# A change to a kernel

A Trainium2 kernel in Tile. Each change is traced through the code before it is run; then its result is given, and at the end why.

## The inputs

From the reference program:

~~~python
kernel_name = 'mk_perceiver_d2_seqx_r4_ae4c87'
~~~

The reference program's inputs, by name, type and shape:

~~~text
x: float32 [32, 64, 256]
ctx_1024: float32 [32, 256, 256]
mask_1x1xSxS2_ik1: int32 [1, 1, 64, 256]
L0_xattn_ln1_g: float32 [256]
L0_xattn_ln1_b: float32 [256]
L0_xattn_ln2_g: float32 [256]
L0_xattn_ln2_b: float32 [256]
L0_xattn_Wq: float32 [256, 1024]
L0_xattn_Wkv: float32 [256, 2048]
L0_xattn_Wo: float32 [1024, 256]
L0_attn_Wq: float32 [256, 256]
L0_attn_bq: float32 [256]
L0_attn_Wk: float32 [256, 256]
L0_attn_bk: float32 [256]
L0_attn_Wv: float32 [256, 256]
L0_attn_bv: float32 [256]
L0_attn_gamma: float32 [256]
L0_attn_beta: float32 [256]
L0_ffn_w_gate: int32 [768, 256]
L0_ffn_w_up: int32 [768, 256]
L0_ffn_w_down: int32 [256, 768]
L1_xattn_Wq: float32 [256, 256]
L1_xattn_bq: float32 [256]
L1_xattn_Wk: float32 [256, 256]
L1_xattn_bk: float32 [256]
L1_xattn_Wv: float32 [256, 256]
L1_xattn_bv: float32 [256]
L1_xattn_Wo: float32 [256, 256]
L1_xattn_bo: float32 [256]
L1_attn_ln_w: float32 [256]
L1_attn_ln_b: float32 [256]
L1_attn_Wi: float32 [64, 256]
L1_attn_bi: float32 [64]
L1_attn_Wf: float32 [64, 256]
L1_attn_bf: float32 [64]
L1_attn_Wz: float32 [64, 256]
L1_attn_bz: float32 [64]
L1_attn_Wo: float32 [64, 256]
L1_attn_bo: float32 [64]
L1_attn_Wp: float32 [256, 64]
L1_attn_bp: float32 [256]
L1_ffn_Wr: float32 [256, 8]
L1_ffn_br: float32 [8]
L1_ffn_W1: float32 [8, 256, 1024]
L1_ffn_b1: float32 [8, 1024]
L1_ffn_W2: float32 [8, 1024, 256]
L1_ffn_b2: float32 [8, 256]
~~~

## The kernel

This version passes the check below. Parts that the changes do not touch are left out, as marked.

~~~python
from contextlib import ExitStack
import concourse.bass as bass
import concourse.tile as tile
from concourse import mybir
from concourse.masks import make_identity
from concourse._compat import with_exitstack
F32 = mybir.dt.float32
I32 = mybir.dt.int32
AF = mybir.ActivationFunctionType
ALU = mybir.AluOpType
AX = mybir.AxisListType
P = 128
B, S, D = 32, 64, 256
S2 = 256
NT = B * S
NTILE = NT // P
KD = D // P
EPS = 1e-5
PP = {}
for _n, _w in (
    ("ln1_g", 2), ("ln1_b", 2), ("ln2_g", 2), ("ln2_b", 2), ("a_bq", 2), ("x_bq", 2), ("x_bk", 2),
    ("s_lnw", 2), ("s_lnb", 2), ("s_bi", 1), ("s_bf", 1), ("s_bz", 1), ("s_bo", 1), ("b1", 64),
):
    PP[_n] = (sum(w for _, w in PP.values()), _w)
NPP = sum(w for _, w in PP.values())
ROWS = {}
# ... lines 27 to 30 left out
NROWS = sum(w for _, w in ROWS.values())
@with_exitstack
def kernel_body(ctx: ExitStack, tc: tile.TileContext, d: dict, out: bass.AP):
    nc = tc.nc
    const = ctx.enter_context(tc.tile_pool(name="const", bufs=1))
    small = ctx.enter_context(tc.tile_pool(name="small", bufs=2))
    psum = ctx.enter_context(tc.tile_pool(name="psum", bufs=2, space=bass.MemoryType.PSUM))
    def ps_mm(shape, name):
        return psum.tile(shape, F32, tag="mm", bufs=3, name=name)
    def ps_s(shape, name):
        return psum.tile(shape, F32, tag="s", bufs=2, name=name)
    def ps_pt(shape, name):
        return psum.tile(shape, F32, tag="pt", bufs=2, name=name)
    def ps_o(shape, name):
        return psum.tile(shape, F32, tag="o", bufs=1, name=name)
    turn = [0]
    def evac(o, i):
        turn[0] += 1
        if turn[0] % 2:
            nc.scalar.copy(o, i)
        else:
            nc.vector.tensor_copy(o, i)
    x = []
    for t in range(NTILE):
        xt = const.tile([P, D], F32, tag=f"x{t}", name=f"x{t}")
        nc.sync.dma_start(out=xt, in_=d["x"][t * P : (t + 1) * P, :])
        x.append(xt)
    pp = const.tile([P, NPP], F32, tag="pp", name="pp")
    nc.scalar.dma_start(out=pp, in_=d["pp"])
    rows = const.tile([P, NROWS], F32, tag="rows", name="rows")
    nc.gpsimd.dma_start(out=rows, in_=d["rows"].to_broadcast([P, NROWS]))
    def ppv(name, j=0):
        at = PP[name][0] + j
        return pp[:, at : at + 1]
    def row(name):
        at, w = ROWS[name]
        return rows[:, at : at + w]
    ident = const.tile([P, P], F32, tag="ident", name="ident")
    make_identity(nc, ident)
    headind = const.tile([P, 8], F32, tag="headind", name="headind")
    bd = const.tile([P, P], F32, tag="bd", name="bd")
    for t_, pat in ((headind, [[-16, 8]]), (bd, [[-16, 8], [0, 16]])):
        nc.gpsimd.memset(t_, 1.0)
        nc.gpsimd.affine_select(
            out=t_, in_=t_, compare_op=ALU.is_ge, fill=0.0, base=0, pattern=pat, channel_multiplier=1
        )
        neg = [[-s_, n_] for s_, n_ in pat]
        nc.gpsimd.affine_select(
            out=t_, in_=t_, compare_op=ALU.is_ge, fill=0.0, base=15, pattern=neg, channel_multiplier=-1
        )
    hm = const.tile([P, 2], F32, tag="hm", name="hm")
    nc.vector.tensor_reduce(hm, headind.rearrange("p (j i) -> p i j", i=2), AX.X, ALU.add)
    nc.vector.tensor_scalar(hm, hm, -0.25, None, ALU.mult)
    def ln_stats(srcs, name):
        n = len(srcs)
        st = small.tile([P, n, 6], F32, tag=f"st{n}", name=f"st_{name}")
        mv = small.tile([P, n, 2], F32, tag=f"mv{n}", name=f"mv_{name}")
        for i, s_ in enumerate(srcs):
            nc.vector.bn_stats(st[:, i, :], s_)
            nc.vector.bn_aggr(mv[:, i, :], st[:, i, :])
        ve = small.tile([P, n], F32, tag=f"ve{n}", name=f"ve_{name}")
        nc.vector.tensor_scalar(ve, mv[:, :, 1], EPS, None, ALU.add)
        r = small.tile([P, n], F32, tag=f"r{n}", name=f"r_{name}")
        nc.scalar.activation(r, ve, AF.Sqrt)
        nc.vector.reciprocal(r, r)
        t_ = small.tile([P, n], F32, tag=f"t{n}", name=f"t_{name}")
        nc.vector.tensor_tensor(t_, r, r, ALU.mult)
        nc.vector.tensor_tensor(t_, t_, ve, ALU.mult)
        nc.vector.tensor_scalar(t_, t_, -0.5, 1.5, ALU.mult, ALU.add)
        nc.vector.tensor_tensor(r, r, t_, ALU.mult)
        return mv, r
    def ln_apply(o, src, mv, r, i):
        nc.vector.tensor_scalar(o, src, mv[:, i, 0:1], r[:, i : i + 1], ALU.subtract, ALU.mult)
    def transposed(dst, srcs, name, g=None, b=None):
        n = len(srcs)
        for kd in range(KD):
            pst = ps_pt([P, n * P], f"tr_{name}_{kd}")
            for i, s_ in enumerate(srcs):
                nc.tensor.transpose(pst[:, i * P : (i + 1) * P], s_[:, kd * P : (kd + 1) * P], ident)
            if g is None:
                evac(dst[:, kd, :], pst)
            else:
                nc.vector.tensor_scalar(dst[:, kd, :], pst, ppv(g, kd), ppv(b, kd), ALU.mult, ALU.add)
    def load(name, shape, src, pool, eng=None, dt=F32):
        t_ = pool.tile(shape, dt, tag=name, name=name)
        (eng or nc.sync).dma_start(out=t_, in_=src)
        return t_
    G = 4
    with ExitStack() as s1:
        w = s1.enter_context(tc.tile_pool(name="s1w", bufs=1))
        p2 = s1.enter_context(tc.tile_pool(name="s1p2", bufs=2))
        p3 = s1.enter_context(tc.tile_pool(name="s1p3", bufs=3))
        wq = w.tile([P, KD, 1024], F32, tag="wq", name="wq")
        nc.scalar.dma_start(out=wq, in_=d["l0x_wq"].rearrange("(k p) n -> p k n", p=P))
        wkv = w.tile([P, KD, 2048], F32, tag="wkv", name="wkv")
        nc.scalar.dma_start(out=wkv, in_=d["l0x_wkv"].rearrange("(k p) n -> p k n", p=P))
        wo = w.tile([P, 8, D], F32, tag="wo", name="wo")
        nc.gpsimd.dma_start(out=wo, in_=d["l0x_wo"].rearrange("(k p) n -> p k n", p=P))
        qbd = []
        for i in range(2):
            q_ = w.tile([P, G, 8, P], F32, tag=f"qbd{i}", name=f"qbd{i}")
            nc.gpsimd.memset(q_, 0.0)
            qbd.append(q_)
        a_wq = load("a_wq", [P, KD, D], d["a_wq"].rearrange("(k p) n -> p k n", p=P), const, nc.gpsimd)
        a_wkv = load("a_wkv", [P, KD, 2 * D], d["a_wkv"].rearrange("(k p) n -> p k n", p=P), const, nc.gpsimd)
        latT = []
        mv, r = ln_stats(x, "x0")
        as_ = []
        for t in range(NTILE):
            a = w.tile([P, D], F32, tag=f"a{t}", name=f"a_{t}")
            ln_apply(a, x[t], mv, r, t)
            as_.append(a)
        mv, r = ln_stats(as_, "a0")
        for t in range(NTILE):
            ln_apply(as_[t], as_[t], mv, r, t)
        for g in range(B // G):
            lt = p2.tile([P, KD, G * S], F32, tag="latT", name=f"latT{g}")
            transposed(lt, as_[2 * g : 2 * g + 2], f"lat{g}", "ln2_g", "ln2_b")
            qb = qbd[g % 2]
            for j2 in range(4):
                pq = ps_mm([P, 2, G, S], f"pq{g}_{j2}")
                for jj in range(2):
                    for kd in range(KD):
                        nc.tensor.matmul(
                            pq[:, jj].rearrange("p b q -> p (b q)"),
                            wq[:, kd, (2 * j2 + jj) * P : (2 * j2 + jj + 1) * P],
                            lt[:, kd, :],
                            start=(kd == 0),
                            stop=(kd == KD - 1),
                        )
                for i in range(2):
                    h_ = slice(64 * i, 64 * i + 64)
                    for jj in range(2):
                        nc.scalar.mul(qb[h_, :, 2 * j2 + jj, 64 * i : 64 * i + 64], pq[h_, jj], 0.125)
            cx = p2.tile([P, 2 * G, D], F32, tag="cx", name=f"cx{g}")
            for b in range(G):
                nc.sync.dma_start(
                    out=cx[:, 2 * b : 2 * b + 2, :],
                    in_=d["ctx"][(g * G + b) * S2 : (g * G + b + 1) * S2, :].rearrange("(t p) d -> p t d", p=P),
                )
            mvc, rc = ln_stats([cx[:, i, :] for i in range(2 * G)], f"c{g}")
            for i in range(2 * G):
                ln_apply(cx[:, i, :], cx[:, i, :], mvc, rc, i)
            vl = oT = None
            for b in range(G):
                par = b % 2
                nm = f"{g}_{b}"
                cT = p2.tile([P, KD, S2], F32, tag="cT", name=f"cT{nm}")
                transposed(cT, [cx[:, 2 * b, :], cx[:, 2 * b + 1, :]], f"c{nm}", "ln1_g", "ln1_b")
                lc, cc = (0, S) if par == 0 else (S2, 0)
                kT = p2.tile([P, 8, S + S2], F32, tag="kT", name=f"kT{nm}")
                for j in range(8):
                    pk = ps_mm([P, S + S2], f"pk{nm}_{j}")
                    for c0, n, src in ((cc, S2, cT), (lc, S, lt[:, :, b * S : (b + 1) * S])):
                        for kd in range(KD):
                            nc.tensor.matmul(
                                pk[:, c0 : c0 + n],
                                wkv[:, kd, j * P : (j + 1) * P],
                                src[:, kd, :],
                                start=(kd == 0),
                                stop=(kd == KD - 1),
                            )
                    evac(kT[:, j, :], pk)
                v = p2.tile([P, 2, 1024], F32, tag="v", name=f"v{nm}")
                todo = [(v[:, k], cT[:, :, k * P : (k + 1) * P]) for k in range(2)]
                if par == 0:
                    vl = p2.tile([P, 1024], F32, tag="vl", name=f"vl{nm}")
                    oT = p2.tile([P, 8, P], F32, tag="oT", name=f"oT{nm}")
                    todo.append((vl, lt[:, :, b * S : b * S + P]))
                for n, (dst, src) in enumerate(todo):
                    for h2 in range(2):
                        pv = ps_mm([P, 512], f"pv{nm}_{n}_{h2}")
                        for kd in range(KD):
                            nc.tensor.matmul(
                                pv,
                                src[:, kd, :],
                                wkv[:, kd, 1024 + 512 * h2 : 1024 + 512 * (h2 + 1)],
                                start=(kd == 0),
                                stop=(kd == KD - 1),
                            )
                        evac(dst[:, 512 * h2 : 512 * (h2 + 1)], pv)
                po = ps_o([P, 8, S], f"po{nm}")
                lr = slice(64 * par, 64 * par + 64)
                for j in range(8):
                    sc = ps_s([P, S + S2], f"sc{nm}_{j}")
                    nc.tensor.matmul(sc, qb[:, b, j, :], kT[:, j, :], start=True, stop=True)
                    nmax = p3.tile([P, 1], F32, tag="nmax", name=f"nmax{nm}_{j}")
                    nc.vector.tensor_reduce(nmax, sc, AX.X, ALU.max, negate=True)
                    pr = p3.tile([P, S + S2], F32, tag="pr", name=f"pr{nm}_{j}")
                    sm = p3.tile([P, 1], F32, tag="sm", name=f"sm{nm}_{j}")
                    nc.scalar.activation(pr, sc, AF.Exp, bias=nmax, accum_out=sm)
                    nc.vector.reciprocal(sm, sm)
                    nc.vector.tensor_scalar(pr, pr, sm, None, ALU.mult)
                    pT_ps = ps_pt([P, 3, P], f"pTp{nm}_{j}")
                    for n, c0 in enumerate((cc, cc + P, 0 if par == 0 else S + S2 - P)):
                        nc.tensor.transpose(pT_ps[:, n, :], pr[:, c0 : c0 + P], ident)
                    pT = p3.tile([P, 3, P], F32, tag="pT", name=f"pT{nm}_{j}")
                    evac(pT, pT_ps)
                    for i in range(2):
                        hd = slice(j * P + 64 * i, j * P + 64 * i + 64)
                        q_ = slice(64 * i, 64 * i + 64)
                        o_ = po[q_, j, :]
                        nc.tensor.matmul(o_, v[:, 0, hd], pT[:, 0, q_], start=True, stop=False)
                        nc.tensor.matmul(o_, v[:, 1, hd], pT[:, 1, q_], start=False, stop=False)
                        nc.tensor.matmul(o_, vl[lr, hd], pT[lr, 2, q_], start=False, stop=True)
                evac(oT[:, :, 64 * par : 64 * par + 64], po)
                if par == 1:
                    t = (g * G + b) // 2
                    pw = ps_mm([P, D], f"pw{nm}")
                    for j in range(8):
                        nc.tensor.matmul(pw, oT[:, j, :], wo[:, j, :], start=(j == 0), stop=(j == 7))
                    nc.vector.tensor_tensor(x[t], pw, x[t], ALU.add)
    lw = ctx.enter_context(tc.tile_pool(name="lw", bufs=1))
    mw = ctx.enter_context(tc.tile_pool(name="mw", bufs=2))
    f_w = {}
    for name, c, n_ in (("f_wg", KD, 768), ("f_wu", KD, 768), ("f_wd", 6, D)):
        f_w[name] = lw.tile([P, c, n_], F32, tag=name, name=name)
    x_wq, x_wk, x_wv, x_wo = (
        load(n, [P, 2, D], d[n].rearrange("(k p) n -> p k n", p=P), lw) for n in ("x_wq", "x_wk", "x_wv", "x_wo")
    )
    s_w = load("s_w", [P, KD, D], d["s_w"].rearrange("(k p) n -> p k n", p=P), lw)
    s_wp = load("s_wp", [P, D], d["s_wp"], lw)
    m_wr = load("m_wr", [P, KD, 8], d["m_wr"].rearrange("(k p) n -> p k n", p=P), lw)
    m_b2 = load("m_b2", [8, D], d["m_b2"], lw)
    def load_expert(e):
        w1 = mw.tile([P, KD, 1024], F32, tag="w1", name=f"w1_{e}")
        nc.sync.dma_start(out=w1, in_=d["m_w1"][e].rearrange("(k p) n -> p k n", p=P))
        w2 = mw.tile([P, 8, D], F32, tag="w2", name=f"w2_{e}")
        nc.sync.dma_start(out=w2, in_=d["m_w2"][e].rearrange("(k p) n -> p k n", p=P))
        return w1, w2
    def normed(pool, g, name):
        src = x[4 * g : 4 * g + 4]
        mv, r = ln_stats(src, f"{name}{g}")
        xn = []
        for i in range(4):
            n_ = pool.tile([P, D], F32, tag=f"xn{i}", name=f"xn_{name}{g}_{i}")
            ln_apply(n_, src[i], mv, r, i)
            xn.append(n_)
        return xn
    with ExitStack() as s2:
        p1 = s2.enter_context(tc.tile_pool(name="s2p1", bufs=1))
        p2 = s2.enter_context(tc.tile_pool(name="s2p2", bufs=2))
        p3 = s2.enter_context(tc.tile_pool(name="s2p3", bufs=3))
        for name in ("f_wg", "f_wu", "f_wd"):
            dst = f_w[name]
            raw = load(f"{name}_i", [P, dst.shape[1], dst.shape[2]],
                       d[name].rearrange("(k p) n -> p k n", p=P), p1, nc.gpsimd, I32)
            for k in range(dst.shape[1]):
                nc.vector.tensor_scalar(dst[:, k, :], raw[:, k, :], 1.0 / 127.0, None, ALU.mult)
        for g in range(4):
            xn = normed(p2, g, "la")
            xT = p2.tile([P, KD, 512], F32, tag="xT", name=f"xT_la{g}")
            transposed(xT, xn, f"la{g}")
            qT = p2.tile([P, KD, 512], F32, tag="qT", name=f"qT{g}")
            for c in range(2):
                pq = ps_mm([P, 512], f"laq{g}_{c}")
                for kd in range(KD):
                    nc.tensor.matmul(
                        pq, a_wq[:, kd, c * P : (c + 1) * P], xT[:, kd, :], start=(kd == 0), stop=(kd == KD - 1)
                    )
                nc.scalar.activation(qT[:, c, :], pq, AF.Relu, bias=ppv("a_bq", c))
            ys = []
            for t in range(4):
                nm = f"{g}_{t}"
                tk = slice(t * P, (t + 1) * P)
                pkv = ps_mm([P, 512], f"lakv{nm}")
                for kd in range(KD):
                    nc.tensor.matmul(pkv, xT[:, kd, tk], a_wkv[:, kd, :], start=(kd == 0), stop=(kd == KD - 1))
                k_ = p3.tile([P, D], F32, tag="lak", name=f"lak{nm}")
                nc.vector.tensor_tensor(k_, pkv[:, 0:D], row("a_bk"), ALU.add)
                nc.scalar.activation(k_, k_, AF.Relu)
                v_ = p3.tile([P, 2, P + 1], F32, tag="lav", name=f"lav{nm}")
                nc.gpsimd.memset(v_[:, :, P : P + 1], 1.0)
                nc.vector.tensor_tensor(
                    v_[:, :, 0:P],
# ... lines 306 to 308 left out
                )
                pc = ps_o([P, 2, P + 8], f"lac{nm}")
                for i in range(2):
                    r_ = slice(64 * i, 64 * i + 64)
                    pk = ps_s([P, 2, P + 1], f"lakvs{nm}_{i}")
                    for c in range(2):
                        nc.tensor.matmul(
                            pk[:, c, :], k_[r_, c * P : (c + 1) * P], v_[r_, c, :], start=True, stop=True
                        )
                    kvb = p3.tile([P, 2, P + 8], F32, tag="kvb", name=f"kvb{nm}_{i}")
                    nc.vector.tensor_tensor(
                        kvb[:, :, 0:P], pk[:, :, 0:P], bd.unsqueeze(1).to_broadcast([P, 2, P]), ALU.mult
                    )
                    nc.vector.tensor_tensor(
                        kvb[:, :, P : P + 8],
                        pk[:, :, P : P + 1].to_broadcast([P, 2, 8]),
                        headind.unsqueeze(1).to_broadcast([P, 2, 8]),
                        ALU.mult,
                    )
                    for c in range(2):
                        nc.tensor.matmul(
                            pc[r_, c, :],
                            qT[:, c, t * P + 64 * i : t * P + 64 * i + 64],
                            kvb[:, c, :],
                            start=True,
                            stop=True,
                        )
                den = p3.tile([P, 2, 8], F32, tag="laden", name=f"laden{nm}")
                nc.vector.tensor_scalar(den, pc[:, :, P : P + 8], 1e-6, None, ALU.max)
                nc.vector.reciprocal(den, den)
                y = p2.tile([P, D], F32, tag=f"y{t}", name=f"y{nm}")
                for c in range(2):
                    nc.vector.tensor_tensor(
                        y[:, c * P : (c + 1) * P].rearrange("p (h e) -> p h e", h=8),
                        pc[:, c, 0:P].rearrange("p (h e) -> p h e", h=8),
                        den[:, c, :].unsqueeze(2).to_broadcast([P, 8, 16]),
                        ALU.mult,
                    )
                nc.gpsimd.tensor_tensor(y, y, xn[t], ALU.add)
                ys.append(y)
            mv, r = ln_stats(ys, f"lay{g}")
            for t in range(4):
                y = ys[t]
                ln_apply(y, y, mv, r, t)
                nc.gpsimd.tensor_tensor(y, y, row("gamma"), ALU.mult)
                nc.gpsimd.tensor_tensor(y, y, row("beta"), ALU.add)
                nc.vector.tensor_tensor(x[4 * g + t], x[4 * g + t], y, ALU.add)
        for g in range(4):
            xn = normed(p2, g, "ff")
            xT = p2.tile([P, KD, 512], F32, tag="xT", name=f"xT_ff{g}")
            transposed(xT, xn, f"ff{g}")
            hT = p2.tile([P, 6, 512], F32, tag="ffh", name=f"ffh{g}")
            for f in range(6):
                pg = ps_mm([P, 512], f"ffg{g}_{f}")
                pu = ps_s([P, 512], f"ffu{g}_{f}")
                for dst, wt in ((pg, f_w["f_wg"]), (pu, f_w["f_wu"])):
                    for kd in range(KD):
                        nc.tensor.matmul(
                            dst, wt[:, kd, f * P : (f + 1) * P], xT[:, kd, :], start=(kd == 0), stop=(kd == KD - 1)
                        )
                sg = p3.tile([P, 512], F32, tag="sg", name=f"sg{g}_{f}")
                nc.scalar.activation(sg, pg, AF.Silu)
                nc.vector.tensor_tensor(hT[:, f, :], pu, sg, ALU.mult)
            for t in range(4):
                pd = ps_mm([P, D], f"ffd{g}_{t}")
                for f in range(6):
                    nc.tensor.matmul(
# ... lines 376 to 378 left out
    with ExitStack() as s4:
        p1 = s4.enter_context(tc.tile_pool(name="s4p1", bufs=1))
        p2 = s4.enter_context(tc.tile_pool(name="s4p2", bufs=2))
        p3 = s4.enter_context(tc.tile_pool(name="s4p3", bufs=3))
        mi = p1.tile([P, S2], I32, tag="mi", name="mi")
        for i in range(2):
            nc.sync.dma_start(out=mi[64 * i : 64 * i + 64, :], in_=d["mask"])
        mb = p1.tile([P, S2], F32, tag="mb", name="mb")
        nc.vector.tensor_scalar(mb, mi, 0.0, 1e20, ALU.is_equal, ALU.mult)
        for g in range(4):
            xn = normed(p2, g, "xa")
            xT = p2.tile([P, KD, 512], F32, tag="xT", name=f"xT_xa{g}")
            transposed(xT, xn, f"xa{g}")
            q = p2.tile([P, 2, 8, 2, S], F32, tag="q", name=f"xq{g}")
            for c in range(2):
                pq = ps_mm([P, 512], f"xaq{g}_{c}")
                for kd in range(KD):
                    nc.tensor.matmul(
                        pq, x_wq[:, kd, c * P : (c + 1) * P], xT[:, kd, :], start=(kd == 0), stop=(kd == KD - 1)
                    )
                for i in range(2):
# ... lines 400 to 407 left out
            for bp in range(4):
                t = 4 * g + bp
                cT = p2.tile([P, KD, 512], F32, tag="xcT", name=f"xcT{t}")
                nc.sync.dma_start(out=cT, in_=d["ctxT"][t])
                kT = p2.tile([P, 2, 512], F32, tag="xkT", name=f"xkT{t}")
# ... lines 413 to 419 left out
                oT = p2.tile([P, 2, 2, S], F32, tag="xoT", name=f"xoT{t}")
                for b2 in range(2):
                    nm = f"{t}_{b2}"
                    b8 = 2 * bp + b2
                    v = p2.tile([P, 2, D], F32, tag="xv", name=f"xv{nm}")
# ... lines 425 to 437 left out
                    sm = p3.tile([P, 8], F32, tag="xsm", name=f"xsm{nm}")
                    for n in range(8):
# ... lines 440 to 450 left out
                        ne = p3.tile([P, S2], F32, tag="xne", name=f"xne{nm}_{n}")
                        nmax = p3.tile([P, 1], F32, tag="xnm", name=f"xnm{nm}_{n}")
                        nc.vector.tensor_tensor_reduce(ne, sc, mb, 1.0, 3.0e38, ALU.add, ALU.min, nmax)
                        pr = p3.tile([P, S2], F32, tag="xpr", name=f"xpr{nm}_{n}")
# ... lines 455 to 458 left out
                        pT = p3.tile([P, 2, P], F32, tag="xpT", name=f"xpT{nm}_{n}")
# ... lines 460 to 469 left out
                    o = p3.tile([P, 8, 16], F32, tag="xo", name=f"xo{nm}")
# ... lines 471 to 490 left out
    NB = B // 2
    with ExitStack() as s5:
        p1 = s5.enter_context(tc.tile_pool(name="s5p1", bufs=1))
        p2 = s5.enter_context(tc.tile_pool(name="s5p2", bufs=2))
        xTs = []
        for g in range(4):
# ... lines 497 to 500 left out
            xT = p1.tile([P, KD, 512], F32, tag=f"slT{g}", name=f"slT{g}")
            transposed(xT, xn, f"sl{g}", "s_lnw", "s_lnb")
            xTs.append(xT)
        def gate_tile(name):
            return p1.tile([P, NB, S + 1], F32, tag=name, name=name)
        li, lf, m, fs, iz, c_ = (gate_tile(n) for n in ("g_li", "g_lf", "g_m", "g_fs", "g_iz", "g_c"))
        z = p1.tile([P, NB, S], F32, tag="g_z", name="g_z")
        o = p1.tile([P, NB, S], F32, tag="g_o", name="g_o")
        tmp = p1.tile([P, NB, S], F32, tag="g_tmp", name="g_tmp")
        for t_, val in ((li, 0.0), (lf, -1e30), (fs, 0.0), (iz, 0.0)):
            nc.vector.memset(t_[:, :, 0:1], val)
        for n, bias in enumerate(("s_bi", "s_bf", "s_bz", "s_bo")):
            for gg in range(2):
# ... lines 514 to 529 left out
                else:
                    nc.scalar.activation((z, o)[n - 2][:, bs, :], pgv, (AF.Tanh, AF.Sigmoid)[n - 2], bias=ppv(bias))
        def flat(t_):
            return t_.rearrange("p b s -> p (b s)")
        nc.vector.tensor_tensor_scan(flat(m), flat(lf), flat(li), 0.0, ALU.add, ALU.max)
# ... lines 535 to 537 left out
        tmp2 = p1.tile([P, NB, S], F32, tag="g_tmp2", name="g_tmp2")
# ... lines 539 to 542 left out
        hT = p1.tile([P, NB, S], F32, tag="g_h", name="g_h")
# ... lines 544 to 554 left out
    E = 8
    with ExitStack() as s6:
        p1 = s6.enter_context(tc.tile_pool(name="s6p1", bufs=1))
        p2 = s6.enter_context(tc.tile_pool(name="s6p2", bufs=2))
        xTs = []
        lg = ps_o([P, NTILE, E], "lg")
        for g in range(4):
            xn = normed(p2, g, "me")
            xT = p1.tile([P, KD, 512], F32, tag=f"meT{g}", name=f"meT{g}")
# ... lines 564 to 574 left out
        def te(name):
            return p1.tile([P, NTILE, E], F32, tag=name, name=name)
        def t1(name):
            return p1.tile([P, NTILE, 1], F32, tag=name, name=name)
        def spread(t_):
            return t_.to_broadcast([P, NTILE, E])
        xs, df, pw_ = te("xs"), te("df"), te("pw")
# ... lines 582 to 587 left out
        nc.vector.tensor_tensor(dm, dm, lo, ALU.subtract)
        def mass(at, dst):
            nc.vector.tensor_tensor(df, xs, spread(at), ALU.subtract)
            nc.vector.scalar_tensor_tensor(pw_, df, 0.0, df, ALU.max, ALU.mult)
            nc.vector.tensor_reduce(dst, pw_, AX.X, ALU.add)
        mass(lo, flo)
        nc.vector.tensor_scalar(flo, flo, -1.0, None, ALU.add)
        for _ in range(25):
# ... lines 596 to 606 left out
        for e in range(E):
            w1, w2 = load_expert(e)
            for g in range(4):
                hT = p2.tile([P, 8, 512], F32, tag="meh", name=f"meh{e}_{g}")
# ... lines 611 to 617 left out
                for t in range(4):
                    t16 = 4 * g + t
                    if e == 0:
                        pgt = ps_pt([E, P], f"pgt{t16}")
                        nc.tensor.matmul(pgt, gate[:, t16, :], ident, start=True, stop=True)
                        gT = p2.tile([E, P], F32, tag="gT", name=f"gT{t16}")
# ... lines 624 to 635 left out
                    if e == E - 1:
                        nc.sync.dma_start(out=out[t16 * P : (t16 + 1) * P, :], in_=x[t16])
def _laid_out(i):
    import numpy as np
    def cols(v):
        return v.reshape(-1, P).T
    def twice(v):
        return np.concatenate([v, v]).reshape(P, 1)
    ctx = i["ctx_1024"].reshape(B, S2, D)
# ... lines 645 to 673 left out
def kernel(**inputs):
# ... lines 675 to 679 left out
    for name, a in _laid_out({k: np.asarray(v) for k, v in inputs.items()}).items():
        a = np.ascontiguousarray(a)
        arrays[f"in_{name}"] = a
        args[name] = nc.dram_tensor(f"in_{name}", a.shape, mybir.dt.from_np(a.dtype), kind="ExternalInput").ap()
    out = nc.dram_tensor("out", (NT, D), F32, kind="ExternalOutput").ap()
# ... lines 685 to 689 left out
~~~

## The check

Each version is built for the chip and then run in the instruction-level simulator with its race detector on. The run must end, and the outputs must be finite and agree with the reference within bounds. A version can fail by a data race, a semaphore race, a deadlock, NaN or inf, wrong values, a read of memory that it has not written, or a refusal by the build. The simulator fills memory that was never written with NaN and refuses most reads of bytes that still belong to an earlier tile. Tile gives a tile its slot at its first write; tiles of one tag take their slots in the order in which the code first writes them, while other ready work may be reordered; a deadlock over slots is found when the kernel is built.

## Change 1, to the kernel above

~~~diff
--- before.py
+++ after.py
@@ -34,15 +34,19 @@
     nc = tc.nc
     const = ctx.enter_context(tc.tile_pool(name="const", bufs=1))
     small = ctx.enter_context(tc.tile_pool(name="small", bufs=2))
-    psum = ctx.enter_context(tc.tile_pool(name="psum", bufs=2, space=bass.MemoryType.PSUM))
+    psum_scope = ctx.enter_context(ExitStack())
+    psum_now = [None]
+    n_bufs = {}
+    def ps(tag, shape, name):
+        return psum_now[0].tile(shape, F32, tag=tag, bufs=n_bufs[tag], name=name)
     def ps_mm(shape, name):
-        return psum.tile(shape, F32, tag="mm", bufs=3, name=name)
+        return ps("mm", shape, name)
     def ps_s(shape, name):
-        return psum.tile(shape, F32, tag="s", bufs=2, name=name)
+        return ps("s", shape, name)
     def ps_pt(shape, name):
-        return psum.tile(shape, F32, tag="pt", bufs=2, name=name)
+        return ps("pt", shape, name)
     def ps_o(shape, name):
-        return psum.tile(shape, F32, tag="o", bufs=1, name=name)
+        return ps("o", shape, name)
     turn = [0]
     def evac(o, i):
         turn[0] += 1
@@ -81,6 +85,8 @@
     hm = const.tile([P, 2], F32, tag="hm", name="hm")
     nc.vector.tensor_reduce(hm, headind.rearrange("p (j i) -> p i j", i=2), AX.X, ALU.add)
     nc.vector.tensor_scalar(hm, hm, -0.25, None, ALU.mult)
+    mhalf = const.tile([P, 16], F32, tag="mhalf", name="mhalf")
+    nc.gpsimd.memset(mhalf, -0.5)
     def ln_stats(srcs, name):
         n = len(srcs)
         st = small.tile([P, n, 6], F32, tag=f"st{n}", name=f"st_{name}")
@@ -91,8 +97,7 @@
         ve = small.tile([P, n], F32, tag=f"ve{n}", name=f"ve_{name}")
         nc.vector.tensor_scalar(ve, mv[:, :, 1], EPS, None, ALU.add)
         r = small.tile([P, n], F32, tag=f"r{n}", name=f"r_{name}")
-        nc.scalar.activation(r, ve, AF.Sqrt)
-        nc.vector.reciprocal(r, r)
+        nc.gpsimd.tensor_tensor(r, ve, mhalf[:, 0:n], ALU.pow)
         t_ = small.tile([P, n], F32, tag=f"t{n}", name=f"t_{name}")
         nc.vector.tensor_tensor(t_, r, r, ALU.mult)
         nc.vector.tensor_tensor(t_, t_, ve, ALU.mult)
@@ -116,130 +121,193 @@
         (eng or nc.sync).dma_start(out=t_, in_=src)
         return t_
     G = 4
+    SK = S2 + S
+    a_wq = load("a_wq", [P, KD, D], d["a_wq"].rearrange("(k p) n -> p k n", p=P), const, nc.gpsimd)
+    a_wkv = load("a_wkv", [P, KD, 2 * D], d["a_wkv"].rearrange("(k p) n -> p k n", p=P), const, nc.gpsimd)
     with ExitStack() as s1:
         w = s1.enter_context(tc.tile_pool(name="s1w", bufs=1))
         p2 = s1.enter_context(tc.tile_pool(name="s1p2", bufs=2))
         p3 = s1.enter_context(tc.tile_pool(name="s1p3", bufs=3))
+        psum_now[0] = s1.enter_context(tc.tile_pool(name="s1ps", bufs=1, space=bass.MemoryType.PSUM))
+        n_bufs.update(mm=2, s=2, pt=2, u=2)
         wq = w.tile([P, KD, 1024], F32, tag="wq", name="wq")
         nc.scalar.dma_start(out=wq, in_=d["l0x_wq"].rearrange("(k p) n -> p k n", p=P))
-        wkv = w.tile([P, KD, 2048], F32, tag="wkv", name="wkv")
-        nc.scalar.dma_start(out=wkv, in_=d["l0x_wkv"].rearrange("(k p) n -> p k n", p=P))
+        wk = w.tile([P, KD, 1024], F32, tag="wk", name="wk")
+        nc.scalar.dma_start(out=wk, in_=d["l0x_wkv"][:, 0:1024].rearrange("(k p) n -> p k n", p=P))
+        wv = w.tile([P, KD, 1024], F32, tag="wv", name="wv")
+        nc.scalar.dma_start(out=wv, in_=d["l0x_wkv"][:, 1024:2048].rearrange("(k p) n -> p k n", p=P))
         wo = w.tile([P, 8, D], F32, tag="wo", name="wo")
         nc.gpsimd.dma_start(out=wo, in_=d["l0x_wo"].rearrange("(k p) n -> p k n", p=P))
-        qbd = []
-        for i in range(2):
-            q_ = w.tile([P, G, 8, P], F32, tag=f"qbd{i}", name=f"qbd{i}")
-            nc.gpsimd.memset(q_, 0.0)
-            qbd.append(q_)
-        a_wq = load("a_wq", [P, KD, D], d["a_wq"].rearrange("(k p) n -> p k n", p=P), const, nc.gpsimd)
-        a_wkv = load("a_wkv", [P, KD, 2 * D], d["a_wkv"].rearrange("(k p) n -> p k n", p=P), const, nc.gpsimd)
-        latT = []
-        mv, r = ln_stats(x, "x0")
-        as_ = []
-        for t in range(NTILE):
-            a = w.tile([P, D], F32, tag=f"a{t}", name=f"a_{t}")
-            ln_apply(a, x[t], mv, r, t)
-            as_.append(a)
-        mv, r = ln_stats(as_, "a0")
-        for t in range(NTILE):
-            ln_apply(as_[t], as_[t], mv, r, t)
+        gb = w.tile([P, 4, KD, P], F32, tag="gb", name="gb")
+        for n, name in enumerate(("ln1_g", "ln1_b", "ln2_g", "ln2_b")):
+            pst = ps_pt([P, KD, P], f"gbp{n}")
+            for kd in range(KD):
+                col = p2.tile([P, P], F32, tag="gbcol", name=f"gbcol{n}_{kd}")
+                nc.vector.tensor_copy(col, ppv(name, kd).to_broadcast([P, P]))
+                nc.tensor.transpose(pst[:, kd, :], col, ident)
+            evac(gb[:, n], pst)
+        def affine(ap, n, width):
+            for k, op in ((n, ALU.mult), (n + 1, ALU.add)):
+                r_ = gb[:, k].rearrange("p k f -> p (k f)").unsqueeze(1).to_broadcast([P, width, D])
+                nc.gpsimd.tensor_tensor(ap, ap, r_, op)
+        wkT = w.tile([P, 8, D], F32, tag="wkT", name="wkT")
+        for j2 in range(4):
+            pst = ps_pt([P, 4, P], f"wkTp{j2}")
+            for jj in range(2):
+                for kd in range(KD):
+                    j = 2 * j2 + jj
+                    nc.tensor.transpose(pst[:, 2 * jj + kd, :], wk[:, kd, j * P : (j + 1) * P], ident)
+            evac(wkT[:, 2 * j2 : 2 * j2 + 2].rearrange("p j f -> p (j f)"), pst.rearrange("p a f -> p (a f)"))
         for g in range(B // G):
+            mv, r = ln_stats(x[2 * g : 2 * g + 2], f"x0_{g}")
+            la = p2.tile([P, 2, D], F32, tag="la", name=f"la{g}")
+            for i in range(2):
+                ln_apply(la[:, i, :], x[2 * g + i], mv, r, i)
+            mv, r = ln_stats([la[:, i, :] for i in range(2)], f"a0_{g}")
+            for i in range(2):
+                ln_apply(la[:, i, :], la[:, i, :], mv, r, i)
+            affine(la, 2, 2)
+            ls = p2.tile([P, 2, D], F32, tag="ls", name=f"ls{g}")
+            nc.sync.dma_start(out=ls[0:64], in_=la[64:128])
+            nc.sync.dma_start(out=ls[64:128], in_=la[0:64])
             lt = p2.tile([P, KD, G * S], F32, tag="latT", name=f"latT{g}")
-            transposed(lt, as_[2 * g : 2 * g + 2], f"lat{g}", "ln2_g", "ln2_b")
-            qb = qbd[g % 2]
+            transposed(lt, [la[:, i, :] for i in range(2)], f"lat{g}")
+            q = w.tile([P, 8, G * S], F32, tag="q", name=f"q{g}")
             for j2 in range(4):
-                pq = ps_mm([P, 2, G, S], f"pq{g}_{j2}")
+                pq = ps_mm([P, 2, G * S], f"pq{g}_{j2}")
                 for jj in range(2):
                     for kd in range(KD):
                         nc.tensor.matmul(
-                            pq[:, jj].rearrange("p b q -> p (b q)"),
+                            pq[:, jj],
                             wq[:, kd, (2 * j2 + jj) * P : (2 * j2 + jj + 1) * P],
                             lt[:, kd, :],
                             start=(kd == 0),
                             stop=(kd == KD - 1),
                         )
+                nc.scalar.mul(q[:, 2 * j2 : 2 * j2 + 2, :], pq, 0.125)
+            qk = w.tile([P, KD, G, 8, 2, S], F32, tag="qk", name=f"qk{g}")
+            for j in range(8):
+                pqk = [ps_mm([P, KD, G * S], f"pqk{g}_{j}_{i}") for i in range(2)]
+                for kd in range(KD):
+                    for i in range(2):
+                        h_ = slice(64 * i, 64 * i + 64)
+                        nc.tensor.matmul(
+                            pqk[i][:, kd], wkT[h_, j, kd * P : (kd + 1) * P], q[h_, j, :], start=True, stop=True
+                        )
                 for i in range(2):
-                    h_ = slice(64 * i, 64 * i + 64)
-                    for jj in range(2):
-                        nc.scalar.mul(qb[h_, :, 2 * j2 + jj, 64 * i : 64 * i + 64], pq[h_, jj], 0.125)
-            cx = p2.tile([P, 2 * G, D], F32, tag="cx", name=f"cx{g}")
-            for b in range(G):
-                nc.sync.dma_start(
-                    out=cx[:, 2 * b : 2 * b + 2, :],
-                    in_=d["ctx"][(g * G + b) * S2 : (g * G + b + 1) * S2, :].rearrange("(t p) d -> p t d", p=P),
-                )
-            mvc, rc = ln_stats([cx[:, i, :] for i in range(2 * G)], f"c{g}")
-            for i in range(2 * G):
-                ln_apply(cx[:, i, :], cx[:, i, :], mvc, rc, i)
-            vl = oT = None
-            for b in range(G):
-                par = b % 2
-                nm = f"{g}_{b}"
-                cT = p2.tile([P, KD, S2], F32, tag="cT", name=f"cT{nm}")
-                transposed(cT, [cx[:, 2 * b, :], cx[:, 2 * b + 1, :]], f"c{nm}", "ln1_g", "ln1_b")
-                lc, cc = (0, S) if par == 0 else (S2, 0)
-                kT = p2.tile([P, 8, S + S2], F32, tag="kT", name=f"kT{nm}")
+                    evac(qk[:, :, :, j, i, :], pqk[i].rearrange("p k (b s) -> p k b s", b=G))
+            for bp in range(2):
+                t = 2 * g + bp
+                cx = p2.tile([P, 4, D], F32, tag="cx", name=f"cx{t}")
+                for b2 in range(2):
+                    b = 2 * t + b2
+                    nc.sync.dma_start(
+                        out=cx[:, 2 * b2 : 2 * b2 + 2, :],
+                        in_=d["ctx"][b * S2 : (b + 1) * S2, :].rearrange("(t p) d -> p t d", p=P),
+                    )
+                mvc, rc = ln_stats([cx[:, i, :] for i in range(4)], f"c{t}")
+                for i in range(4):
+                    ln_apply(cx[:, i, :], cx[:, i, :], mvc, rc, i)
+                affine(cx, 0, 4)
+                uT = w.tile([P, KD, 8, 2, 2, S], F32, tag="uT", name=f"uT{t}")
+                for b2 in range(2):
+                    nm = f"{t}_{b2}"
+                    cT = p2.tile([P, KD, SK + S], F32, tag="cT", name=f"cT{nm}")
+                    transposed(cT[:, :, S:SK], [cx[:, 2 * b2 + i, :] for i in range(2)], f"c{nm}")
+                    b4 = 2 * bp + b2
+                    for c0 in (0, SK):
+                        nc.gpsimd.tensor_copy(cT[:, :, c0 : c0 + S], lt[:, :, b4 * S : (b4 + 1) * S])
+                    lk = [la, ls] if b2 == 0 else [ls, la]
+                    for quad in range(2):
+                        pTp = [ps_pt([P, 4, P], f"pTp{nm}_{quad}_{n}") for n in range(2)]
+                        prs = []
+                        for jp in range(2):
+                            pr = p3.tile([P, 2, SK], F32, tag="pr", name=f"pr{nm}_{quad}_{jp}")
+                            for jj in range(2):
+                                j = 4 * quad + 2 * jp + jj
+                                k0 = 0 if jj else S
+                                sc = ps_s([P, SK], f"sc{nm}_{j}")
+                                for kd in range(KD):
+                                    nc.tensor.matmul(
+                                        sc,
+                                        qk[:, kd, b4, j].rearrange("p i s -> p (i s)"),
+                                        cT[:, kd, k0 : k0 + SK],
+                                        start=(kd == 0),
+                                        stop=(kd == KD - 1),
+                                    )
+                                nmax = p3.tile([P, 1], F32, tag="nmax", name=f"nmax{nm}_{j}", bufs=4)
+                                nc.vector.tensor_reduce(nmax, sc, AX.X, ALU.max, negate=True)
+                                sm = p3.tile([P, 1], F32, tag="sm", name=f"sm{nm}_{j}", bufs=4)
+                                nc.scalar.activation(pr[:, jj, :], sc, AF.Exp, bias=nmax, accum_out=sm)
+                                nc.vector.reciprocal(sm, sm)
+                                nc.vector.tensor_scalar(pr[:, jj, :], pr[:, jj, :], sm, None, ALU.mult)
+                                for n in range(2):
+                                    c0 = n * P + (S if jj else 0)
+                                    nc.tensor.transpose(
+                                        pTp[n][:, 2 * jj + jp, :], pr[:, jj, c0 : c0 + P], ident
+                                    )
+                            prs.append(pr.rearrange("p j k -> p (j k)"))
+                        pT = []
+                        for n in range(2):
+                            pT_ = p2.tile([P, 4, P], F32, tag=f"pT{n}", name=f"pT{nm}_{quad}_{n}")
+                            evac(pT_, pTp[n])
+                            pT.append(pT_)
+                        pl_ps = ps_pt([P, 2, P], f"plp{nm}_{quad}")
+                        for jp in range(2):
+                            nc.tensor.transpose(pl_ps[:, jp, :], prs[jp][:, S2 : S2 + P], ident)
+                        pl = p2.tile([P, 2, P], F32, tag="pl", name=f"pl{nm}_{quad}")
+                        evac(pl, pl_ps)
+                        pus = [ps("u", [P, 4, P], f"pu{nm}_{quad}_{kd}") for kd in range(KD)]
+                        def of_context(n):
+                            for kd in range(KD):
+                                nc.tensor.matmul(
+                                    pus[kd],
+                                    cx[:, 2 * b2 + n, kd * P : (kd + 1) * P],
+                                    pT[n],
+                                    start=(n == 0),
+                                    stop=False,
+                                )
+                        def of_latents(n):
+                            for kd in range(KD):
+                                jj = (kd + n) % 2
+                                h_ = slice(64 * jj, 64 * jj + 64)
+                                nc.tensor.matmul(
+                                    pus[kd][:, 2 * jj : 2 * jj + 2, :],
+                                    lk[jj][h_, bp, kd * P : (kd + 1) * P],
+                                    pl[h_, :, :],
+                                    start=False,
+                                    stop=(n == 1),
+                                )
+                        for n in range(2):
+                            of_context(n)
+                            of_latents(n)
+                        for kd in range(KD):
+                            evac(
+                                uT[:, kd, 4 * quad : 4 * quad + 4, :, b2, :],
+                                pus[kd].rearrange("p j (i s) -> p j i s", i=2),
+                            )
+                oT = p2.tile([P, 8, P], F32, tag="oT", name=f"oT{t}")
+                for j4 in range(2):
+                    po = ps_mm([P, 4, P], f"po{t}_{j4}")
+                    for jj in range(4):
+                        j, at = 4 * j4 + jj, 4 * j4 + 2 * (jj % 2) + jj // 2
+                        for kd in range(KD):
+                            for i in range(2):
+                                nc.tensor.matmul(
+                                    po[64 * i : 64 * i + 64, jj, :],
+                                    wv[:, kd, j * P + 64 * i : j * P + 64 * i + 64],
+                                    uT[:, kd, at, i].rearrange("p b s -> p (b s)"),
+                                    start=(kd == 0),
+                                    stop=(kd == KD - 1),
+                                )
+                    evac(oT[:, 4 * j4 : 4 * j4 + 4, :], po)
+                pw = ps_mm([P, D], f"pw{t}")
                 for j in range(8):
-                    pk = ps_mm([P, S + S2], f"pk{nm}_{j}")
-                    for c0, n, src in ((cc, S2, cT), (lc, S, lt[:, :, b * S : (b + 1) * S])):
-                        for kd in range(KD):
-                            nc.tensor.matmul(
-                                pk[:, c0 : c0 + n],
-                                wkv[:, kd, j * P : (j + 1) * P],
-                                src[:, kd, :],
-                                start=(kd == 0),
-                                stop=(kd == KD - 1),
-                            )
-                    evac(kT[:, j, :], pk)
-                v = p2.tile([P, 2, 1024], F32, tag="v", name=f"v{nm}")
-                todo = [(v[:, k], cT[:, :, k * P : (k + 1) * P]) for k in range(2)]
-                if par == 0:
-                    vl = p2.tile([P, 1024], F32, tag="vl", name=f"vl{nm}")
-                    oT = p2.tile([P, 8, P], F32, tag="oT", name=f"oT{nm}")
-                    todo.append((vl, lt[:, :, b * S : b * S + P]))
-                for n, (dst, src) in enumerate(todo):
-                    for h2 in range(2):
-                        pv = ps_mm([P, 512], f"pv{nm}_{n}_{h2}")
-                        for kd in range(KD):
-                            nc.tensor.matmul(
-                                pv,
-                                src[:, kd, :],
-                                wkv[:, kd, 1024 + 512 * h2 : 1024 + 512 * (h2 + 1)],
-                                start=(kd == 0),
-                                stop=(kd == KD - 1),
-                            )
-                        evac(dst[:, 512 * h2 : 512 * (h2 + 1)], pv)
-                po = ps_o([P, 8, S], f"po{nm}")
-                lr = slice(64 * par, 64 * par + 64)
-                for j in range(8):
-                    sc = ps_s([P, S + S2], f"sc{nm}_{j}")
-                    nc.tensor.matmul(sc, qb[:, b, j, :], kT[:, j, :], start=True, stop=True)
-                    nmax = p3.tile([P, 1], F32, tag="nmax", name=f"nmax{nm}_{j}")
-                    nc.vector.tensor_reduce(nmax, sc, AX.X, ALU.max, negate=True)
-                    pr = p3.tile([P, S + S2], F32, tag="pr", name=f"pr{nm}_{j}")
-                    sm = p3.tile([P, 1], F32, tag="sm", name=f"sm{nm}_{j}")
-                    nc.scalar.activation(pr, sc, AF.Exp, bias=nmax, accum_out=sm)
-                    nc.vector.reciprocal(sm, sm)
-                    nc.vector.tensor_scalar(pr, pr, sm, None, ALU.mult)
-                    pT_ps = ps_pt([P, 3, P], f"pTp{nm}_{j}")
-                    for n, c0 in enumerate((cc, cc + P, 0 if par == 0 else S + S2 - P)):
-                        nc.tensor.transpose(pT_ps[:, n, :], pr[:, c0 : c0 + P], ident)
-                    pT = p3.tile([P, 3, P], F32, tag="pT", name=f"pT{nm}_{j}")
-                    evac(pT, pT_ps)
-                    for i in range(2):
-                        hd = slice(j * P + 64 * i, j * P + 64 * i + 64)
-                        q_ = slice(64 * i, 64 * i + 64)
-                        o_ = po[q_, j, :]
-                        nc.tensor.matmul(o_, v[:, 0, hd], pT[:, 0, q_], start=True, stop=False)
-                        nc.tensor.matmul(o_, v[:, 1, hd], pT[:, 1, q_], start=False, stop=False)
-                        nc.tensor.matmul(o_, vl[lr, hd], pT[lr, 2, q_], start=False, stop=True)
-                evac(oT[:, :, 64 * par : 64 * par + 64], po)
-                if par == 1:
-                    t = (g * G + b) // 2
-                    pw = ps_mm([P, D], f"pw{nm}")
-                    for j in range(8):
-                        nc.tensor.matmul(pw, oT[:, j, :], wo[:, j, :], start=(j == 0), stop=(j == 7))
-                    nc.vector.tensor_tensor(x[t], pw, x[t], ALU.add)
+                    nc.tensor.matmul(pw, oT[:, j, :], wo[:, j, :], start=(j == 0), stop=(j == 7))
+                nc.vector.tensor_tensor(x[t], pw, x[t], ALU.add)
+    psum_now[0] = psum_scope.enter_context(tc.tile_pool(name="psum", bufs=1, space=bass.MemoryType.PSUM))
+    n_bufs.clear()
+    n_bufs.update(mm=3, s=2, pt=2, o=1)
     lw = ctx.enter_context(tc.tile_pool(name="lw", bufs=1))
     mw = ctx.enter_context(tc.tile_pool(name="mw", bufs=2))
     f_w = {}
~~~

### Trace

1. Hunks in order.
- PSUM: one pool becomes a stage-1 pool `s1ps` (mm=2, s=2, pt=2, u=2) and a later pool `psum` (mm=3, s=2, pt=2, o=1).
- New `mhalf` [P,16], memset to -0.5 on GpSimd.
- `ln_stats`: Sqrt plus reciprocal becomes GpSimd `ALU.pow`.
- Stage 1 rewritten: `a_wq`/`a_wkv` loaded earlier; new `wk`, `wv`, `gb`, `wkT`, `la`, `ls`, `q`, `qk`, `uT`, `cT` of width 384, `pTp`, `pl`, `pus`; `qbd`, `kT`, `v`, `vl` removed.
- `_laid_out` is partly left out; the diff does not touch it.

2. PSUM banks. Stage 1 has 2+2+2+2 = 8 slots. Largest tiles per partition: mm [2,256] or [4,128] = 2048 B, s [320] = 1280 B, pt [4,128] = 2048 B, u 2048 B. Each fits a bank, 8 in all. The second pool (3+2+2+1 = 8) opens after `s1` closes. `ps_o` is not called in stage 1, where `n_bufs` has no "o".

3. SBUF per partition, in KiB. const: x 16, ident and bd 1, a_wq 2, a_wkv 4, plus `pp` and `rows` (width left out). w: wq, wk, wv, wo 32, gb 4, wkT 8, q 8, qk 2·4·8·2·64·4 B = 32, uT 16; 100. p2, doubled: gbcol 0.5, la 2, ls 2, lt 2, cx 4, cT 3, pT0/1 4, pl 1, oT 4 = 22.5, so 45. p3: pr 2.5·3 = 7.5. About 176 plus `rows` and `small`, against about 208 usable.

4. `pow`. Operands `r`, `ve`, `mhalf[:, 0:n]` are fp32 SBUF, legal memory for GpSimd; n is 2 or 4 in printed calls, within 16. `ve` ≥ EPS > 0, so the result is finite, and the Newton step follows. On `pow` as a GpSimd operation the Trainium skill does not say; this stays open as a build risk. The memset and the `pow` are tile accesses that Tile orders.

5. `gb` and `affine`. `col[p, f] = g[kd·128+p]`; the transpose gives `pst[f, kd, p] = g[kd·128+p]`, a row of 256 on every partition. `gb[:, n]` is written for n = 0..3 before `affine`. `affine(la, 2, 2)` takes ln2, `affine(cx, 0, 4)` takes ln1, matching the removed `transposed` arguments. Both `transposed` calls now pass no g, so the affine is applied once.

6. Algebra. `wkT[p, j, kd·128+f] = wk[f, kd, j·128+p]`. `pqk[i][:, kd]` contracts 64 head dims of head 2j+i and gives Wk_h·q_h by input dim. The two row tiles i = 0, 1 write separate tiles, so separate banks. Both mm slots are live together; `pq` was freed by `nc.scalar.mul` into `q`, which needs no mm slot. Scores `sc` = qk·cT equal q·k with the 0.125 folded in. `q`, `qk` have one slot; trip g+1 waits only on readers of trip g.

7. `cT` coverage. Columns 64..320 come from `transposed`, 0..64 and 320..384 from the two GpSimd copies of `lt`. jj=0: k0=64, keys [ctx 256, lat 64]. jj=1: k0=0, keys [lat 64, ctx 256]. Context transposes read c0 = 0,128 (jj=0) and 64,192 (jj=1), ending at 320. Flattened `prs[jp][:, 256:384]` is jj=0 columns 256..320 followed by jj=1 columns 0..64: both latent blocks. All written before the read.

8. Slots of tag pt. Per quad: `pTp[0]`, `pTp[1]` hold both slots until the evacs into `pT0`/`pT1`; `pl_ps` then takes a freed one. Could `transposed` for the next b2 seize a slot first? Tiles of a tag are first written in code order, so it follows `pl_ps`. `pr` has 3 slots with 2 live per quad, and `pus` 2 with 2 live. No cycle forms.

9. Latent rows. Column slot in `pTp` is 2·jj+jp; `pl[h_, jp, :]` fills `pus` slots 2jj, 2jj+1 with jp = 0, 1: consistent. b2=0: batch tokens sit in `la[0:64]`; jj=0 uses `la[0:64]`, jj=1 uses `ls[64:128] = la[0:64]`. b2=1: jj=0 uses `ls[0:64] = la[64:128]`, jj=1 uses `la[64:128]`. Index `bp` picks x[2g+bp]. The swap DMAs are issued after `affine(la…)` and cover all of `ls`.

10. Accumulation in `pus`. Issue order on TensorE, trip (any quad):
 a. ctx0 → pus0, full array, start; ctx0 → pus1, start
 b. lat n=0: pus0 slots 0:2 from rows 0..63; pus1 slots 2:4 from rows 64..127
 c. ctx1 → pus0, pus1, full array
 d. lat n=1: pus0 slots 2:4 from rows 64..127; pus1 slots 0:2 from rows 0..63.
Each bank gets one start covering all 512 columns and 128 partitions; later matmuls add. Every slot receives ctx0, ctx1 and one latent term. Are two row tiles written into one bank at once? The Trainium skill, "PSUM — Partial Sum Buffer", states that different row tiles may not reach one bank together, measured within one tiling mode. Adjacent half-height matmuls in b and d go to different banks. The two different row tiles into pus0 (b rows 0..63, d rows 64..127) have the two full-array matmuls of c between them, which occupy all rows; the Trainium skill, "TensorE: Matmul & The Clock Gate", has matmuls start and end in program order. What remains is a half-height matmul followed by a full one into one bank (b then c); these are not two row tiles of one tiling mode, though a conservative detector could flag the pair.

11. Stop flags. For pus0 the only `stop=True` is the d matmul on slots 2:4; slots 0:2 last see c with `stop=False`. The same PSUM skill page states that the last flag has no effect on hardware, so values are unaffected. A bank-level group is opened once and closed once. A builder check per column range is not shown.

12. `uT` and `po`. Slot 4·quad+2jj+jp holds head pair j = 4·quad+2jp+jj. In the `po` loop local index jj maps to at = 2(jj%2)+jj//2: 0→0, 1→2, 2→1, 3→3, which inverts it. `uT` is fully written over quad, kd, b2 before `po`. In `po`, order for each jj: (kd0,i0 start), (kd0,i1 start), (kd1,i0), (kd1,i1). Does the second start clear the first group's bits? i=0 writes quadrants 0-1, i=1 quadrants 2-3, and clearing is per bank × written quadrant, so no. The start of jj+1 comes after jj's groups finish, clearing bits only. `pq` and `pqk` groups likewise run one after another. `oT` columns (b, s) match the token order of `x[t]`; t = 15 on the last trip reads ctx batch 31.

13. Removed pieces. `qbd` memsets go with their only reader. `x[t]` is read by `ln_stats` at the head of trip g and updated later in that trip; no other trip reads it. All waits are generated by Tile.

14. Weighing. No certain fault was found in indices, coverage, slots or space. Possible faults, by order met: a build refusal over GpSimd `pow` or SBUF space, then a bank conflict report on `pus`. The riskiest new access is the half-height latent matmul into `pus[kd]`, closed by `jj = (kd + n) % 2` with `of_context(n)` issued between the two `of_latents` calls. The forecast is a pass.

Verdict before the run: it passes the check (chance of passing: 66 in 100).

### Result

The version failed with a data race.

~~~text
PsumBankConflict: PSUM bank conflict (core 0): PE WRITE(pu0_0_0_0_433) and the earlier PE WRITE(pu0_0_0_0_433) both use PSUM bank 6, partitions 0-31, and nothing orders them: the earlier instruction is PE instruction #107 and engine PE is only synchronized with PE instructions through #104. PSUM collision: two Tensor Engine matmuls from different row tiles (stationary operands at SBUF partitions 0 and 64, tiling mode 64x128) write the same PSUM bank quadrant (partitions 0-127 and 0-127) without ordering. The PE array runs different row tiles of one tiling mode concurrently; on trn2 this is NRT error 1004 (PSUM_COLLISION) at 4 or more fp32 columns per matmul and silently wrong sums at 1-2 columns.
Prior Instruction I-437 :  PE Matmult wait:S[Activation_49]>=26 out=[dt.float32@pu0_0_0_0_433_set:[[512, 128], [1, 256]]] in=[dt.float32@pl0_0_0_431_set:[[256, 64], [1, 256]], dt.float32@la0_212_set:[[512, 64], [1, 128]]] start_tensor_calc=False stop_tensor_calc=False tile_size=(64, 128) tile_position=(0, 0) 
Current Instruction I-441 :  PE Matmult out=[dt.float32@pu0_0_0_0_433_set+256:[[512, 128], [1, 256]]] in=[dt.float32@pl0_0_0_431_set+16384:[[256, 64], [1, 256]], dt.float32@ls0_234_set+32768:[[512, 64], [1, 128]]] start_tensor_calc=False stop_tensor_calc=True tile_size=(64, 128) tile_position=(64, 0)  update:S[PE_49]+=7
~~~

## Trying a fix

The message names two writes of `pu0_0_0_0_433`. I-437 is `of_latents(0)` for kd=0: jj=0, `la` rows 0..63, tile (0, 0), columns 0..255. I-441 is `of_latents(1)` for kd=0: jj=1, `ls` rows 64..127, tile (64, 0), columns from +256. PE is known complete only through #104, before #107. Step 10 saw the pair but counted the two full-array `of_context(1)` matmuls between as ordering; queue order does not supply it. The change's `pus[kd]`, holding both jj, set this off. Without a wait or an explicit drain between them, the two 64x128 row tiles here need separate banks. Indexing `pus` by jj, with kd as columns inside, supplies that within the same two slots. Each column group must then finish before the next start clears the bank's written bits. `pqk` already splits by row tile.

~~~diff
--- before.py
+++ after.py
@@ -258,33 +258,30 @@
                         pl = p2.tile([P, 2, P], F32, tag="pl", name=f"pl{nm}_{quad}")
                         evac(pl, pl_ps)
-                        pus = [ps("u", [P, 4, P], f"pu{nm}_{quad}_{kd}") for kd in range(KD)]
-                        def of_context(n):
+                        pus = [ps("u", [P, KD, 2, P], f"pu{nm}_{quad}_{jj}") for jj in range(2)]
+                        for jj in range(2):
+                            h_ = slice(64 * jj, 64 * jj + 64)
                             for kd in range(KD):
+                                for n in range(2):
+                                    nc.tensor.matmul(
+                                        pus[jj][:, kd],
+                                        cx[:, 2 * b2 + n, kd * P : (kd + 1) * P],
+                                        pT[n][:, 2 * jj : 2 * jj + 2, :],
+                                        start=(n == 0),
+                                        stop=False,
+                                    )
                                 nc.tensor.matmul(
-                                    pus[kd],
-                                    cx[:, 2 * b2 + n, kd * P : (kd + 1) * P],
-                                    pT[n],
-                                    start=(n == 0),
-                                    stop=False,
-                                )
-                        def of_latents(n):
-                            for kd in range(KD):
-                                jj = (kd + n) % 2
-                                h_ = slice(64 * jj, 64 * jj + 64)
-                                nc.tensor.matmul(
-                                    pus[kd][:, 2 * jj : 2 * jj + 2, :],
+                                    pus[jj][:, kd],
                                     lk[jj][h_, bp, kd * P : (kd + 1) * P],
                                     pl[h_, :, :],
                                     start=False,
-                                    stop=(n == 1),
+                                    stop=True,
                                 )
-                        for n in range(2):
-                            of_context(n)
-                            of_latents(n)
                         for kd in range(KD):
-                            evac(
-                                uT[:, kd, 4 * quad : 4 * quad + 4, :, b2, :],
-                                pus[kd].rearrange("p j (i s) -> p j i s", i=2),
-                            )
+                            for jj in range(2):
+                                at = 4 * quad + 2 * jj
+                                evac(
+                                    uT[:, kd, at : at + 2, :, b2, :],
+                                    pus[jj][:, kd].rearrange("p j (i s) -> p j i s", i=2),
+                                )
                 oT = p2.tile([P, 8, P], F32, tag="oT", name=f"oT{t}")
                 for j4 in range(2):
~~~

Bank jj now sees only full-array matmuls and latent matmuls from rows 64·jj, so the reported pair cannot recur; reuse of a slot waits for its evacuations. Tile size stays 2048 B, with two slots. Context, context, latent finish for one kd before the next start, so cleared bits lose no sum. The four evacuations write the same `uT` places. The main risk is a later fault that this early stop hid. Chance of passing: 85 in 100.

The patched version passed the check.

The run bears out the cause: no conflict is reported once each `pus[jj]` bank receives latent matmuls from one row tile only; the patched version was not run on a chip. The patch cures the fault rather than quieting the check. It gives up the 512-column context matmuls and the single evacuation per `kd`: eight context matmuls of 256 columns and four evacuations per quad replace four and two. The printed code shows no further place to mend.

## Why change 1 failed

The rule comes from the message and from the Trainium skill, "PSUM — Partial Sum Buffer": different row tiles may not use one bank at once, and software must synchronize them. Disjoint columns do not help.

Before the change, the half-height matmuls into `po` read `vl[lr, hd]`, and `lr` depends only on `par`, which is fixed for a given `po`. Each of those tiles therefore took its half-height matmuls from one row position only.

On trn2 overlapping writes of this kind raise error 1004 at four or more columns, and these have 256. Whether the full-array matmuls in between would keep this pair apart on a chip was not run.

The trace in hindsight. Step 10 found the exact pair and closed it wrongly, because the matmuls of c "occupy all rows". It took in-order start and end, plus intervening matmuls, for synchronization. The PSUM page cited in that step leaves synchronization to software, and no engine reads `pus` between b and d.

Step 10 then suspected the wrong kind of pair, a half-height beside a full-array matmul in one bank; the patched version keeps such a mix and passes. Step 14 repeated the false closure with `jj = (kd + n) % 2`, the very line that sends both halves into each bank. Step 13 notes that Tile generates the waits, but between two TensorE writes to one tile Tile gives only queue order, so none comes from there. The build risk of step 4 did not occur, and the patched version keeps `ALU.pow`. The space sums of steps 2 and 3 recount correctly.

To carry over. When matmuls take operands from partition slices such as 0..63 and 64..127, list for each PSUM tile every row position that writes it, not only the adjacent pairs. Two row tiles of one mode that write the same bank and quadrant need a wait or an explicit drain between them, or separate tiles; other matmuls queued between them are not a synchronization.
